# A change to a kernel

A Trainium2 kernel in raw Bass. Each change is traced through the code before it is run; then its result is given, and at the end why.

## The kernel

This version passes the check below.

~~~python
from contextlib import ExitStack
import concourse.bass as bass
from concourse import mybir
F32 = mybir.dt.float32
F32R = mybir.dt.float32r
I32 = mybir.dt.int32
ALU = mybir.AluOpType
ACT = mybir.ActivationFunctionType
P = 128
QUAD = 32
QUADS = P // QUAD
LOOKED_UP = [4, 6, 7, 8, 11, 12, 15, 20, 21]
ROWS_K = 125
def runs(features):
    out = []
    for n, f in enumerate(features):
        if out and out[-1][1] + out[-1][2] == f:
            out[-1][2] += 1
        else:
            out.append([n, f, 1])
    return out
def build_tower(nc, ids, ids_by_feature, dense_ctx_t, tables, W1, b1, W2, b2, W3, out):
    batch, FEATS = ids.shape
    D = tables[0].shape[1]
    TILES = batch // P
    CTX = dense_ctx_t.shape[0]
    H1, H2 = W2.shape
    H1C, H2C = H1 // P, H2 // P
    SLOTS = (FEATS - 1 + 1) // QUADS + 1
    MOVED_SLOTS = 3
    K_SLOTS = SLOTS - MOVED_SLOTS
    SHORT = QUADS * MOVED_SLOTS - 2
    GAP = QUAD - SHORT
    assert QUADS * 2 * MOVED_SLOTS - 2 <= GAP
    FIRST_SLOT = [1, 1, 0, 0]
    CTX_ROWS = CTX // 2
    assert CTX_ROWS <= SHORT
    gathered_features = [f for f in range(FEATS) if f not in LOOKED_UP]
    FGROUPS = [gathered_features[n:n + 4] for n in range(0, len(gathered_features), 4)]
    NFG = len(FGROUPS)
    NK = len(LOOKED_UP)
    CH = tables[LOOKED_UP[0]].shape[0] // ROWS_K
    SPRAY = 120
    RING = 3
    DVE_CH = CH - 1
    SG = QUADS
    UNITG = 8
    UNITS = P // (SG * UNITG)
    WIDTH = SG * (FEATS - 1)
    ROWS = QUAD * (SG - 1) + FEATS
    with ExitStack() as ctx:
        def sb(name, shape, dt=F32):
            return ctx.enter_context(nc.sbuf_tensor(name, shape, dt))
        def pb(name, shape):
            return ctx.enter_context(nc.psum_tensor(name, shape, F32))
        def sem(name):
            return ctx.enter_context(nc.semaphore(name))
        ids_sb = sb("ids_sb", [P, TILES, FEATS], I32)
        emb = sb("emb", [P, TILES, sum(map(len, FGROUPS)), D])
        embT = sb("embT", [P, TILES, P, QUAD])
        table = sb("table", [P, RING, CH, D])
        idrow = sb("idrow", [P, RING, batch], I32)
        idrel = sb("idrel", [P, 2, batch])
        hi = sb("hi", [P, 2, CH, D], F32R)
        lo = sb("lo", [P, 2, CH, D], F32R)
        onehot = sb("onehot", [P, 2, CH, batch], F32R)
        base_i = sb("base_i", [P, 1], I32)
        base_f = sb("base_f", [P, 1])
        pairs = sb("pairs", [P, 2, SLOTS, P])
        w1_sb = sb("w1_sb", [P, K_SLOTS, H1])
        w2_sb = sb("w2_sb", [P, H1C, H2])
        w3_sb = sb("w3_sb", [P, H2C])
        b1_sb = sb("b1_sb", [P, H1C])
        b2_sb = sb("b2_sb", [P, H2C])
        h1T = sb("h1T", [P, H1C, P])
        h2T = sb("h2T", [P, H2C, P])
        y_sb = sb("y_sb", [P, TILES])
        ident = sb("ident", [P, P])
        warm = sb("warm", [P, 1])
        chunk = sb("chunk", [P, 1])
        near = sb("near", [P, batch])
        tr_ps = pb("tr_ps", [P, 2, 4, P])
        gram_ps = pb("gram_ps", [P, 2, UNITG, P])
        acc = pb("acc", [P, 2, 4 * P])
        ids_loaded = sem("ids_loaded")
        table_loaded = [sem(f"table_loaded{r}") for r in range(RING)]
        gathered = [sem(f"gathered{g}") for g in range(NFG)]
        w1_zeroed = sem("w1_zeroed")
        pads_zeroed = sem("pads_zeroed")
        ident_zero = sem("ident_zero")
        ident_ready = sem("ident_ready")
        base_i_ready = sem("base_i_ready")
        base_f_ready = sem("base_f_ready")
        idrel_ready = sem("idrel_ready")
        near_ready = sem("near_ready")
        chunk_ready = sem("chunk_ready")
        weights_loaded = sem("weights_loaded")
        w1_loaded = sem("w1_loaded")
        onehot_by_dve = sem("onehot_by_dve")
        onehot_by_act = sem("onehot_by_act")
        hi_ready = sem("hi_ready")
        lo_ready = sem("lo_ready")
        looked_up = sem("looked_up")
        vectors_out = sem("vectors_out")
        transposed = sem("transposed")
        embT_by = [sem("embT_by_dve"), sem("embT_by_act")]
        gram_done = sem("gram_done")
        pairs_by_dve = sem("pairs_by_dve")
        pairs_by_act = sem("pairs_by_act")
        rows_moved = [sem("rows_moved0"), sem("rows_moved1")]
        pairs_zeroed = sem("pairs_zeroed")
        ctx_loaded = sem("ctx_loaded")
        h1_done = sem("h1_done")
        relu1_by_act = sem("relu1_by_act")
        relu1_by_dve = sem("relu1_by_dve")
        h2_done = sem("h2_done")
        relu2_by_act = sem("relu2_by_act")
        relu2_by_dve = sem("relu2_by_dve")
        y_done = sem("y_done")
        y_copied = sem("y_copied")
        stored = sem("stored")
        def tr(t, groups):
            return [("transposes", t, g) for g in groups] if t < TILES else []
        STEPS = tr(1, range(NK - 1 - NFG, NFG - 1)) + [("gram", 0, 0), ("gram", 0, 1)]
        STEPS += tr(1, [NFG - 1]) + [("gram", 0, 2), ("gram", 0, 3)]
        for t in range(1, TILES - 1):
            STEPS += [("gram", t, 0), ("gram", t, 1)] + tr(t + 1, [0]) + [("gram", t, 2), ("h1", t - 1, None)]
            STEPS += tr(t + 1, [1]) + [("h2", t - 1, None), ("gram", t, 3)] + tr(t + 1, [2]) + [("y", t - 1, None)]
            STEPS += tr(t + 1, range(3, NFG))
        t = TILES - 1
        STEPS += [("gram", t, u) for u in range(UNITS)]
        STEPS += [("h1", t - 1, None), ("h2", t - 1, None), ("h1", t, None), ("y", t - 1, None),
                  ("h2", t, None), ("y", t, None)]
        MOVES = QUADS
        IN_LOOKUPS = [(0, g) for g in range(NFG)] + [(1, g) for g in range(NK - 1 - NFG)]
        def tr_index(t, g):
            return t * NFG + g
        def h2_ps(t, m):
            return acc[:, m, 2 * P:3 * P] if t < TILES - 2 else gram_ps[:, 0, 4 * m, :]
        def y_ps(t):
            return acc[:, 1, 3 * P + t:3 * P + t + 1] if t < TILES - 2 else gram_ps[:, 1, 0, t:t + 1]
        block = ctx.enter_context(nc.Block())
        @block.sync
        def _(sp):
            def load_table(k):
                f, r = LOOKED_UP[k], k % RING
                if k >= RING:
                    sp.wait_ge(lo_ready, k - RING + 1)
                src = tables[f].rearrange("(k c) d -> k c d", c=CH)
                sp.dma_start(idrow[0:ROWS_K, r, :],
                             ids_by_feature[f].partition_broadcast(ROWS_K)).then_inc(table_loaded[r], 16)
                sp.dma_start(table[0:SPRAY, r, :, :], src[0:SPRAY, :, :]).then_inc(table_loaded[r], 16)
                sp.dma_start(table[SPRAY:ROWS_K, r, :, :], src[SPRAY:, :, :]).then_inc(table_loaded[r], 16)
            sp.dma_start(ids_sb[:, :, :], ids.rearrange("(p t) f -> p t f", t=TILES)).then_inc(ids_loaded, 16)
            for k in range(RING):
                load_table(k)
            def load_context(t):
                for q in range(2):
                    sp.dma_start(pairs[QUAD * q:QUAD * q + CTX_ROWS, t % 2, 0, :],
                                 dense_ctx_t[CTX_ROWS * q:CTX_ROWS * (q + 1), t, :]).then_inc(ctx_loaded, 16)
            sp.dma_start(b1_sb[:, :], b1).then_inc(weights_loaded, 16)
            sp.dma_start(b2_sb[:, :], b2).then_inc(weights_loaded, 16)
            sp.dma_start(w3_sb[:, :], W3).then_inc(weights_loaded, 16)
            for k in range(RING, NK):
                load_table(k)
            sp.wait_ge(w1_zeroed, 1)
            row = 0
            for j in range(1, FEATS):
                a, q = divmod(j + 1, QUADS)
                at = QUAD * q + (GAP if a < MOVED_SLOTS else 0)
                sp.dma_start(w1_sb[at:at + j, a if a < MOVED_SLOTS else a - MOVED_SLOTS, :],
                             W1[row:row + j, :]).then_inc(w1_loaded, 16)
                row += j
            for q in range(2):
                sp.dma_start(w1_sb[QUAD * q + GAP:QUAD * q + GAP + CTX_ROWS, 0, :],
                             W1[row:row + CTX_ROWS, :]).then_inc(w1_loaded, 16)
                row += CTX_ROWS
            sp.dma_start(w2_sb[:, :, :], W2.rearrange("(c k) n -> k c n", k=P)).then_inc(weights_loaded, 16)
            sp.wait_ge(pairs_zeroed, 1)
            load_context(0)
            load_context(1)
            for t in range(TILES):
                sp.wait_ge(pairs_by_dve, UNITS * (t + 1))
                sp.wait_ge(pairs_by_act, UNITS * (t + 1))
                sp.wait_ge(ctx_loaded, 16 * 2 * min(t + 2, TILES))
                for q in range(QUADS):
                    sp.dma_start(pairs[QUAD * q + GAP:QUAD * (q + 1), t % 2, MOVED_SLOTS:2 * MOVED_SLOTS, :],
                                 pairs[QUAD * q:QUAD * q + SHORT, t % 2, 0:MOVED_SLOTS, :]).then_inc(rows_moved[t % 2], 16)
                if t + 2 < TILES:
                    sp.wait_ge(rows_moved[t % 2], 16 * MOVES * (t // 2 + 1))
                    load_context(t + 2)
            sp.wait_ge(y_copied, 2)
            sp.dma_start(out.rearrange("(p t) o -> p (t o)", t=TILES), y_sb[:, :]).then_inc(stored, 16)
            sp.wait_ge(stored, 16)
        @block.gpsimd
        def _(pool):
            nc.gpsimd.iota(base_i[:, :], pattern=[[0, 1]], base=0, channel_multiplier=-CH).then_inc(base_i_ready, 1)
            nc.gpsimd.memset(ident[:, :], 0.0).then_inc(ident_zero, 1)
            pool.wait_ge(ident_zero, 1)
            nc.gpsimd.affine_select(out=ident[:, :], in_=ident[:, :], compare_op=ALU.not_equal, fill=1.0,
                                    base=0, pattern=[[-1, P]], channel_multiplier=1).then_inc(ident_ready, 1)
            nc.gpsimd.memset(w1_sb[:, :, :], 0.0).then_inc(w1_zeroed, 1)
            pool.wait_ge(ids_loaded, 16)
            for t in range(TILES):
                n = 0
                for g, group in enumerate(FGROUPS):
                    if t > 0:
                        pool.wait_ge(gathered[g], 16 * len(group) * t)
                    for f in group:
                        pool.indirect_dma_start(emb[:, t, n, :], None, tables[f],
                                                bass.IndirectOffsetOnAxis(ids_sb[:, t, f:f + 1], 0),
                                                ).then_inc(gathered[g], 16)
                        n += 1
        @block.tensor
        def _(pe):
            def transposes(t, g):
                n = tr_index(t, g)
                pe.wait_ge(gathered[g], 16 * len(FGROUPS[g]) * (t + 1))
                if n >= 2:
                    pe.wait_ge(embT_by[n % 2], n // 2)
                first = sum(map(len, FGROUPS[:g]))
                for k in range(len(FGROUPS[g])):
                    last = nc.tensor.transpose(tr_ps[:, n % 2, k, :], emb[:, t, first + k, :], ident[:, :])
                last.then_inc(transposed, 1)
            def look_up(k):
                b = k % 2
                pe.wait_ge(hi_ready, k + 1)
                if k >= 2:
                    pe.wait_ge(vectors_out, k - 1)
                for c in range(CH):
                    if c < DVE_CH:
                        pe.wait_ge(onehot_by_dve, DVE_CH * k + c + 1)
                    else:
                        pe.wait_ge(onehot_by_act, k + 1)
                    nc.tensor.matmul(acc[:, b, :], hi[0:ROWS_K, b, c, :], onehot[0:ROWS_K, b, c, :],
                                     start=(c == 0), stop=False)
                pe.wait_ge(lo_ready, k + 1)
                for c in range(CH):
                    last = nc.tensor.matmul(acc[:, b, :], lo[0:ROWS_K, b, c, :], onehot[0:ROWS_K, b, c, :],
                                            start=False, stop=(c == CH - 1))
                last.then_inc(looked_up, 1)
            def gram(t, n):
                if n == 0:
                    groups = tr_index(t + 1, 0)
                    pe.wait_ge(embT_by[0], -(-groups // 2))
                    pe.wait_ge(embT_by[1], groups // 2)
                u = UNITS * t + n
                if u >= 2:
                    pe.wait_ge(pairs_by_dve, u - 1)
                    pe.wait_ge(pairs_by_act, u - 1)
                vectors = embT[:, t, :, :].rearrange("d p f -> d (p f)")
                for g in range(UNITG):
                    p0 = SG * (UNITG * n + g)
                    last = nc.tensor.matmul(gram_ps[0:ROWS, u % 2, g, 0:WIDTH], vectors[:, QUAD * p0:QUAD * p0 + ROWS],
                                            embT[:, t, p0:p0 + SG, 1:FEATS], start=True, stop=True)
                last.then_inc(gram_done, 1)
            def h1(t):
                pe.wait_ge(pairs_by_dve, UNITS * (t + 1))
                pe.wait_ge(pairs_by_act, UNITS * (t + 1))
                pe.wait_ge(w1_loaded, 16 * (FEATS + 1))
                pe.wait_ge(rows_moved[t % 2], 16 * MOVES * (t // 2 + 1))
                for n in range(H1C):
                    for a in range(K_SLOTS):
                        last = nc.tensor.matmul(acc[:, n // 2, P * (n % 2):P * (n % 2 + 1)],
                                                w1_sb[:, a, P * n:P * (n + 1)], pairs[:, t % 2, a + MOVED_SLOTS, :],
                                                start=(a == 0), stop=(a == K_SLOTS - 1))
                    if n % 2 == 1:
                        last.then_inc(h1_done, 1)
            def h2(t):
                pe.wait_ge(weights_loaded, 16 * 4)
                pe.wait_ge(relu1_by_act, t + 1)
                pe.wait_ge(relu1_by_dve, t + 1)
                if t >= TILES - 2:
                    pe.wait_ge(pairs_by_dve, UNITS * TILES)
                    pe.wait_ge(pairs_by_act, UNITS * TILES)
                for m in range(H2C):
                    for c in range(H1C):
                        last = nc.tensor.matmul(h2_ps(t, m), w2_sb[:, c, P * m:P * (m + 1)], h1T[:, c, :],
                                                start=(c == 0), stop=(c == H1C - 1))
                    last.then_inc(h2_done, 1)
            def y(t):
                pe.wait_ge(relu2_by_act, t + 1)
                pe.wait_ge(relu2_by_dve, t + 1)
                for m in range(H2C):
                    last = nc.tensor.matmul(y_ps(t), h2T[:, m, :], w3_sb[:, m:m + 1],
                                            start=(m == 0), stop=(m == H2C - 1))
                last.then_inc(y_done, 1)
            pe.wait_ge(ident_ready, 1)
            for k in range(NK):
                if k >= 1:
                    transposes(*IN_LOOKUPS[k - 1])
                look_up(k)
            pe.wait_ge(vectors_out, NK)
            pe.wait_ge(pads_zeroed, 1)
            for kind, t, arg in STEPS:
                if kind == "transposes":
                    transposes(t, arg)
                elif kind == "gram":
                    gram(t, arg)
                elif kind == "h1":
                    h1(t)
                elif kind == "h2":
                    h2(t)
                else:
                    y(t)
        def move_pairs(copy, t, n, s):
            view = gram_ps[QUAD * s:QUAD * s + FEATS, (UNITS * t + n) % 2, :, :]
            p0 = SG * UNITG * n
            for q in range(QUADS):
                a = FIRST_SLOT[q]
                col = (FEATS - 1) * s + QUADS * a + q - 2
                src = view[:, :, col:col + QUADS * (SLOTS - 1 - a) + 1:QUADS]
                dst = pairs[QUAD * q:QUAD * q + FEATS, t % 2, a:SLOTS, p0 + s:p0 + SG * UNITG:SG]
                last = copy(dst.rearrange("r a g -> r g a"), src)
            return last
        def move_vectors(copy, t, g):
            for k, f, n in runs(FGROUPS[g]):
                last = copy(embT[:, t, :, f:f + n],
                            tr_ps[:, tr_index(t, g) % 2, k:k + n, :].rearrange("d f p -> d p f"))
            return last
        @block.vector
        def _(dve):
            def transposes(t, g):
                if tr_index(t, g) % 2 == 0:
                    dve.wait_ge(transposed, tr_index(t, g) + 1)
                    move_vectors(nc.vector.tensor_copy, t, g).then_inc(embT_by[0], 1)
            nc.vector.memset(chunk[:, :], -float(CH - 1)).then_inc(chunk_ready, 1)
            dve.wait_ge(base_i_ready, 1)
            nc.vector.tensor_copy(base_f[:, :], base_i[:, :]).then_inc(base_f_ready, 1)
            nc.vector.memset(pairs[:, :, 0, :], 0.0)
            nc.vector.memset(pairs[:, :, SLOTS - 1, :], 0.0).then_inc(pairs_zeroed, 1)
            nc.vector.memset(embT[:, :, :, FEATS:QUAD], 0.0).then_inc(pads_zeroed, 1)
            for k in range(NK):
                r, b = k % RING, k % 2
                dve.wait_ge(idrel_ready, k + 1)
                if k >= 2:
                    dve.wait_ge(looked_up, k - 1)
                for c in range(DVE_CH):
                    nc.vector.tensor_scalar(onehot[0:ROWS_K, b, c, :], idrel[0:ROWS_K, b, :], float(c), None,
                                            ALU.is_equal).then_inc(onehot_by_dve, 1)
                dve.wait_ge(hi_ready, k + 1)
                nc.vector.tensor_tensor(lo[0:ROWS_K, b, :, :], table[0:ROWS_K, r, :, :], hi[0:ROWS_K, b, :, :],
                                        ALU.subtract).then_inc(lo_ready, 1)
                if k >= 2:
                    transposes(*IN_LOOKUPS[k - 2])
            transposes(*IN_LOOKUPS[NK - 2])
            for kind, t, arg in STEPS:
                if kind == "transposes":
                    transposes(t, arg)
                elif kind == "gram":
                    if t >= 2 and arg == 0:
                        dve.wait_ge(h1_done, 2 * (t - 1))
                    dve.wait_ge(gram_done, UNITS * t + arg + 1)
                    for s in (0, 1):
                        last = move_pairs(nc.vector.tensor_copy, t, arg, s)
                    last.then_inc(pairs_by_dve, 1)
                elif kind == "h1":
                    dve.wait_ge(weights_loaded, 16 * 4)
                    dve.wait_ge(h1_done, 2 * t + 2)
                    for n in (2, 3):
                        last = nc.vector.tensor_scalar(h1T[:, n, :], acc[:, 1, P * (n % 2):P * (n % 2 + 1)],
                                                       b1_sb[:, n:n + 1], 0.0, ALU.add, ALU.max)
                    last.then_inc(relu1_by_dve, 1)
                elif kind == "h2":
                    dve.wait_ge(h2_done, 2 * t + 2)
                    nc.vector.tensor_scalar(h2T[:, 1, :], h2_ps(t, 1), b2_sb[:, 1:2], 0.0,
                                            ALU.add, ALU.max).then_inc(relu2_by_dve, 1)
            dve.wait_ge(y_done, TILES)
            n = TILES - 2
            nc.vector.tensor_copy(y_sb[:, n:TILES], gram_ps[:, 1, 0, n:TILES]).then_inc(y_copied, 1)
            nc.vector.tensor_copy(y_sb[:, 0:n], acc[:, 1, 3 * P:3 * P + n]).then_inc(y_copied, 1)
        @block.scalar
        def _(act):
            def transposes(t, g):
                if tr_index(t, g) % 2 == 1:
                    act.wait_ge(transposed, tr_index(t, g) + 1)
                    move_vectors(nc.scalar.copy, t, g).then_inc(embT_by[1], 1)
            def vectors(k):
                act.wait_ge(looked_up, k + 1)
                nc.scalar.copy(embT[:, :, :, LOOKED_UP[k]],
                               acc[:, k % 2, :].rearrange("d (t p) -> d t p", t=TILES)).then_inc(vectors_out, 1)
            act.wait_ge(chunk_ready, 1)
            nc.scalar.activation(warm[:, :], chunk[:, :], ACT.Square)
            act.wait_ge(base_f_ready, 1)
            for k in range(NK):
                r, b = k % RING, k % 2
                act.wait_ge(table_loaded[r], 16 * 3 * (k // RING + 1))
                if k >= 2:
                    act.wait_ge(looked_up, k - 1)
                nc.scalar.activation(idrel[0:ROWS_K, b, :], idrow[0:ROWS_K, r, :], ACT.Identity,
                                     bias=base_f[0:ROWS_K, :]).then_inc(idrel_ready, 1)
                nc.scalar.copy(hi[0:ROWS_K, b, :, :], table[0:ROWS_K, r, :, :]).then_inc(hi_ready, 1)
                act.wait_ge(idrel_ready, k + 1)
                nc.scalar.activation(near[0:ROWS_K, :], idrel[0:ROWS_K, b, :], ACT.Square,
                                     bias=chunk[0:ROWS_K, :]).then_inc(near_ready, 1)
                act.wait_ge(near_ready, k + 1)
                nc.scalar.activation(onehot[0:ROWS_K, b, CH - 1, :], near[0:ROWS_K, :], ACT.Relu,
                                     bias=1.0, scale=-1.0).then_inc(onehot_by_act, 1)
                if k >= 1:
                    vectors(k - 1)
                if k >= 2:
                    transposes(*IN_LOOKUPS[k - 2])
            transposes(*IN_LOOKUPS[NK - 2])
            vectors(NK - 1)
            for kind, t, arg in STEPS:
                if kind == "transposes":
                    transposes(t, arg)
                elif kind == "gram":
                    if t >= 2 and arg == 0:
                        act.wait_ge(h1_done, 2 * (t - 1))
                    act.wait_ge(gram_done, UNITS * t + arg + 1)
                    for s in (2, 3):
                        last = move_pairs(nc.scalar.copy, t, arg, s)
                    last.then_inc(pairs_by_act, 1)
                elif kind == "h1":
                    act.wait_ge(weights_loaded, 16 * 4)
                    act.wait_ge(h1_done, 2 * t + 1)
                    for n in (0, 1):
                        last = nc.scalar.activation(h1T[:, n, :], acc[:, 0, P * n:P * (n + 1)], ACT.Relu,
                                                    bias=b1_sb[:, n:n + 1])
                    last.then_inc(relu1_by_act, 1)
                elif kind == "h2":
                    act.wait_ge(h2_done, 2 * t + 1)
                    nc.scalar.activation(h2T[:, 0, :], h2_ps(t, 0), ACT.Relu,
                                         bias=b2_sb[:, 0:1]).then_inc(relu2_by_act, 1)
def kernel(**inputs):
    import numpy as np
    import concourse.bacc as bacc
    from concourse.bass_utils import run_bass_kernel_spmd
    ids, ctx = inputs["ids"], inputs["dense_ctx"]
    tiles = ids.shape[0] // P
    laid = {
        "ids": ids,
        "ids_by_feature": ids.reshape(P, tiles, -1).transpose(2, 1, 0).reshape(-1, ids.shape[0]),
        "ctx_t": ctx.reshape(P, tiles, -1).transpose(2, 1, 0),
        "W1": inputs["W_top1"],
        "b1": inputs["b_top1"].reshape(-1, P).T,
        "W2": inputs["W_top2"],
        "b2": inputs["b_top2"].reshape(-1, P).T,
        "W3": inputs["W_top3"].reshape(-1, P).T,
    }
    feats = ids.shape[1]
    for f in range(feats):
        laid[f"tbl_{f}"] = inputs[f"tbl_{f}"]
    nc = bacc.Bacc("TRN2", target_bir_lowering=False, num_devices=1)
    arrays, aps = {}, {}
    for name, a in laid.items():
        a = np.ascontiguousarray(a)
        arrays[f"in_{name}"] = a
        aps[name] = nc.dram_tensor(f"in_{name}", a.shape, mybir.dt.from_np(a.dtype), kind="ExternalInput").ap()
    out = nc.dram_tensor("out_y", (ids.shape[0], 1), F32, kind="ExternalOutput").ap()
    build_tower(nc, aps["ids"], aps["ids_by_feature"], aps["ctx_t"], [aps[f"tbl_{f}"] for f in range(feats)],
                aps["W1"], aps["b1"], aps["W2"], aps["b2"], aps["W3"], out)
    r = run_bass_kernel_spmd(nc, [arrays], core_ids=[0])
    return r.results[0]["out_y"]
~~~

## The check

Each version is built for the chip and then run in the instruction-level simulator with its race detector on. The run must end, and the outputs must be finite and agree with the reference within bounds. A version can fail by a data race, a semaphore race, a deadlock, NaN or inf, wrong values, a read of memory that it has not written, or a refusal by the build. The simulator fills memory that was never written with NaN and refuses most reads of bytes that still belong to an earlier tile.

## Change 1, to the kernel above

~~~diff
--- before.py
+++ after.py
@@ -42,12 +42,13 @@
     CH = tables[LOOKED_UP[0]].shape[0] // ROWS_K
     SPRAY = 120
     RING = 3
+    WARM = 12
     DVE_CH = CH - 1
     SG = QUADS
     UNITG = 8
     UNITS = P // (SG * UNITG)
     WIDTH = SG * (FEATS - 1)
-    ROWS = QUAD * (SG - 1) + FEATS
+    ROWS = QUAD * (SG - 1) + FEATS - 1
     with ExitStack() as ctx:
         def sb(name, shape, dt=F32):
             return ctx.enter_context(nc.sbuf_tensor(name, shape, dt))
@@ -125,8 +126,8 @@
         STEPS += tr(1, [NFG - 1]) + [("gram", 0, 2), ("gram", 0, 3)]
         for t in range(1, TILES - 1):
             STEPS += [("gram", t, 0), ("gram", t, 1)] + tr(t + 1, [0]) + [("gram", t, 2), ("h1", t - 1, None)]
-            STEPS += tr(t + 1, [1]) + [("h2", t - 1, None), ("gram", t, 3)] + tr(t + 1, [2]) + [("y", t - 1, None)]
-            STEPS += tr(t + 1, range(3, NFG))
+            STEPS += tr(t + 1, [1]) + [("h2", t - 1, None)] + tr(t + 1, [2]) + [("y", t - 1, None)]
+            STEPS += tr(t + 1, range(3, NFG)) + [("gram", t, 3)]
         t = TILES - 1
         STEPS += [("gram", t, u) for u in range(UNITS)]
         STEPS += [("h1", t - 1, None), ("h2", t - 1, None), ("h1", t, None), ("y", t - 1, None),
@@ -135,10 +136,16 @@
         IN_LOOKUPS = [(0, g) for g in range(NFG)] + [(1, g) for g in range(NK - 1 - NFG)]
         def tr_index(t, g):
             return t * NFG + g
+        def h1_ps(t, n):
+            if t < TILES - 1:
+                return acc[:, n // 2, P * (n % 2):P * (n % 2 + 1)]
+            return acc[:, n, 0:P] if n < 2 else gram_ps[:, 1, 4 * (n - 2), :]
         def h2_ps(t, m):
             return acc[:, m, 2 * P:3 * P] if t < TILES - 2 else gram_ps[:, 0, 4 * m, :]
         def y_ps(t):
-            return acc[:, 1, 3 * P + t:3 * P + t + 1] if t < TILES - 2 else gram_ps[:, 1, 0, t:t + 1]
+            return acc[:, 0, 3 * P + t:3 * P + t + 1] if t < TILES - 2 else tr_ps[:, 0, 0, t:t + 1]
+        def h1_read(t, n):
+            return H1C * t + (n + 1 if t == TILES - 1 else 2 * (n // 2 + 1))
         block = ctx.enter_context(nc.Block())
         @block.sync
         def _(sp):
@@ -240,6 +247,9 @@
                                             start=False, stop=(c == CH - 1))
                 last.then_inc(looked_up, 1)
             def gram(t, n):
+                if t == 0 and n == 0:
+                    pe.wait_ge(vectors_out, NK)
+                    pe.wait_ge(pads_zeroed, 1)
                 if n == 0:
                     groups = tr_index(t + 1, 0)
                     pe.wait_ge(embT_by[0], -(-groups // 2))
@@ -261,37 +271,39 @@
                 pe.wait_ge(rows_moved[t % 2], 16 * MOVES * (t // 2 + 1))
                 for n in range(H1C):
                     for a in range(K_SLOTS):
-                        last = nc.tensor.matmul(acc[:, n // 2, P * (n % 2):P * (n % 2 + 1)],
+                        last = nc.tensor.matmul(h1_ps(t, n),
                                                 w1_sb[:, a, P * n:P * (n + 1)], pairs[:, t % 2, a + MOVED_SLOTS, :],
                                                 start=(a == 0), stop=(a == K_SLOTS - 1))
-                    if n % 2 == 1:
-                        last.then_inc(h1_done, 1)
+                    last.then_inc(h1_done, 1)
             def h2(t):
                 pe.wait_ge(weights_loaded, 16 * 4)
-                pe.wait_ge(relu1_by_act, t + 1)
-                pe.wait_ge(relu1_by_dve, t + 1)
                 if t >= TILES - 2:
                     pe.wait_ge(pairs_by_dve, UNITS * TILES)
                     pe.wait_ge(pairs_by_act, UNITS * TILES)
-                for m in range(H2C):
-                    for c in range(H1C):
+                for c in range(H1C):
+                    if t < TILES - 2 and c == 0:
+                        pe.wait_ge(relu1_by_act, 2 * t + 2)
+                        pe.wait_ge(relu1_by_dve, 2 * t + 2)
+                    elif t >= TILES - 2:
+                        pe.wait_ge(relu1_by_act if c < 2 else relu1_by_dve, 2 * t + c % 2 + 1)
+                    for m in range(H2C):
                         last = nc.tensor.matmul(h2_ps(t, m), w2_sb[:, c, P * m:P * (m + 1)], h1T[:, c, :],
                                                 start=(c == 0), stop=(c == H1C - 1))
-                    last.then_inc(h2_done, 1)
+                        if c == H1C - 1:
+                            last.then_inc(h2_done, 1)
             def y(t):
-                pe.wait_ge(relu2_by_act, t + 1)
-                pe.wait_ge(relu2_by_dve, t + 1)
                 for m in range(H2C):
+                    pe.wait_ge((relu2_by_act, relu2_by_dve)[m], t + 1)
                     last = nc.tensor.matmul(y_ps(t), h2T[:, m, :], w3_sb[:, m:m + 1],
                                             start=(m == 0), stop=(m == H2C - 1))
                 last.then_inc(y_done, 1)
             pe.wait_ge(ident_ready, 1)
+            for _ in range(WARM):
+                nc.tensor.matmul(tr_ps[:, 1, 0, :], ident[:, :], ident[:, :], start=True, stop=True)
             for k in range(NK):
                 if k >= 1:
                     transposes(*IN_LOOKUPS[k - 1])
                 look_up(k)
-            pe.wait_ge(vectors_out, NK)
-            pe.wait_ge(pads_zeroed, 1)
             for kind, t, arg in STEPS:
                 if kind == "transposes":
                     transposes(t, arg)
@@ -304,13 +316,13 @@
                 else:
                     y(t)
         def move_pairs(copy, t, n, s):
-            view = gram_ps[QUAD * s:QUAD * s + FEATS, (UNITS * t + n) % 2, :, :]
+            view = gram_ps[QUAD * s:QUAD * s + FEATS - 1, (UNITS * t + n) % 2, :, :]
             p0 = SG * UNITG * n
             for q in range(QUADS):
                 a = FIRST_SLOT[q]
                 col = (FEATS - 1) * s + QUADS * a + q - 2
                 src = view[:, :, col:col + QUADS * (SLOTS - 1 - a) + 1:QUADS]
-                dst = pairs[QUAD * q:QUAD * q + FEATS, t % 2, a:SLOTS, p0 + s:p0 + SG * UNITG:SG]
+                dst = pairs[QUAD * q:QUAD * q + FEATS - 1, t % 2, a:SLOTS, p0 + s:p0 + SG * UNITG:SG]
                 last = copy(dst.rearrange("r a g -> r g a"), src)
             return last
         def move_vectors(copy, t, g):
@@ -349,26 +361,25 @@
                     transposes(t, arg)
                 elif kind == "gram":
                     if t >= 2 and arg == 0:
-                        dve.wait_ge(h1_done, 2 * (t - 1))
+                        dve.wait_ge(h1_done, H1C * (t - 1))
                     dve.wait_ge(gram_done, UNITS * t + arg + 1)
                     for s in (0, 1):
                         last = move_pairs(nc.vector.tensor_copy, t, arg, s)
                     last.then_inc(pairs_by_dve, 1)
                 elif kind == "h1":
                     dve.wait_ge(weights_loaded, 16 * 4)
-                    dve.wait_ge(h1_done, 2 * t + 2)
                     for n in (2, 3):
-                        last = nc.vector.tensor_scalar(h1T[:, n, :], acc[:, 1, P * (n % 2):P * (n % 2 + 1)],
-                                                       b1_sb[:, n:n + 1], 0.0, ALU.add, ALU.max)
-                    last.then_inc(relu1_by_dve, 1)
+                        dve.wait_ge(h1_done, h1_read(t, n))
+                        nc.vector.tensor_scalar(h1T[:, n, :], h1_ps(t, n), b1_sb[:, n:n + 1], 0.0,
+                                                ALU.add, ALU.max).then_inc(relu1_by_dve, 1)
                 elif kind == "h2":
                     dve.wait_ge(h2_done, 2 * t + 2)
                     nc.vector.tensor_scalar(h2T[:, 1, :], h2_ps(t, 1), b2_sb[:, 1:2], 0.0,
                                             ALU.add, ALU.max).then_inc(relu2_by_dve, 1)
             dve.wait_ge(y_done, TILES)
             n = TILES - 2
-            nc.vector.tensor_copy(y_sb[:, n:TILES], gram_ps[:, 1, 0, n:TILES]).then_inc(y_copied, 1)
-            nc.vector.tensor_copy(y_sb[:, 0:n], acc[:, 1, 3 * P:3 * P + n]).then_inc(y_copied, 1)
+            nc.vector.tensor_copy(y_sb[:, n:TILES], tr_ps[:, 0, 0, n:TILES]).then_inc(y_copied, 1)
+            nc.vector.tensor_copy(y_sb[:, 0:n], acc[:, 0, 3 * P:3 * P + n]).then_inc(y_copied, 1)
         @block.scalar
         def _(act):
             def transposes(t, g):
@@ -407,18 +418,17 @@
                     transposes(t, arg)
                 elif kind == "gram":
                     if t >= 2 and arg == 0:
-                        act.wait_ge(h1_done, 2 * (t - 1))
+                        act.wait_ge(h1_done, H1C * (t - 1))
                     act.wait_ge(gram_done, UNITS * t + arg + 1)
                     for s in (2, 3):
                         last = move_pairs(nc.scalar.copy, t, arg, s)
                     last.then_inc(pairs_by_act, 1)
                 elif kind == "h1":
                     act.wait_ge(weights_loaded, 16 * 4)
-                    act.wait_ge(h1_done, 2 * t + 1)
                     for n in (0, 1):
-                        last = nc.scalar.activation(h1T[:, n, :], acc[:, 0, P * n:P * (n + 1)], ACT.Relu,
-                                                    bias=b1_sb[:, n:n + 1])
-                    last.then_inc(relu1_by_act, 1)
+                        act.wait_ge(h1_done, h1_read(t, n))
+                        nc.scalar.activation(h1T[:, n, :], h1_ps(t, n), ACT.Relu,
+                                             bias=b1_sb[:, n:n + 1]).then_inc(relu1_by_act, 1)
                 elif kind == "h2":
                     act.wait_ge(h2_done, 2 * t + 1)
                     nc.scalar.activation(h2T[:, 0, :], h2_ps(t, 0), ACT.Relu,
~~~

### Trace

1. Hunks in diff order.
- `WARM = 12` is new. `ROWS` drops by one partition, which touches the `gram_ps` output.
- STEPS: `("gram", t, 3)` moves to the end of the body for t = 1..TILES-2.
- `h1_ps` and `h1_read` are new. `y_ps` moves to `acc[:, 0, ...]` and `tr_ps[:, 0, 0, ...]`.
- The waits on `vectors_out` and `pads_zeroed` move into `gram(0, 0)`.
- `h1_done` counts once per chunk. `h2` swaps its loops and splits its waits. `y` splits its waits.
- Twelve warm matmuls go into `tr_ps[:, 1, 0, :]`.
- `move_pairs` moves FEATS-1 rows.
- DVE and ACT thresholds on `h1_done` change, and `relu1_by_*` count 2 per tile. The final copies read the new places.

2. Sizes. `acc[:, b, :]` has 4*P columns and receives `batch` columns, so batch = 512 and TILES = 4. Chunks (0,1) and (2,3) give H1C = 4, and H2C = 2. `move_pairs` at q=3, s=3 must stay within WIDTH, and `STEPS` must continue where `IN_LOOKUPS` ends. FEATS = 27 fits both: SLOTS = 7, K_SLOTS = 4, NFG = 5, NK = 9. PSUM has `tr_ps` 2 banks, `gram_ps` 4 (two per slot) and `acc` 2, which is all 8.

3. Does one row fewer lose a pair? Pair (i, j) has i < j <= 26, so i <= 25, which is 26 rows. ROWS = 96 + 26 = 122. The view for s=3 is partitions 96..121, inside the written 0..121. Largest column: 26*3 + 24 + 3 - 2 = 103 < WIDTH = 104.

4. Is row 26 of `pairs` now unwritten where `h1` reads it? `h1` reads slots 3..6 on all 128 partitions. In slots 3..5 the DMA writes rows GAP=22..31 of each quadrant, and move_pairs writes 0..25. In slot 6 rows 26..31 come from `memset(pairs[:, :, SLOTS - 1, :], 0.0)`. That memset precedes every `pairs_by_dve` increment on DVE, and PE waits on those. Weight rows there are zero too. The DMA source is rows 0..9 of slots 0..2, which are all still written. No NaN enters.

5. Warm matmuls: `ident` is complete after `ident_ready`. Output is tr_ps slot 1. Its next writer is transposes index 1 on the same engine, and the Trainium skill's TensorE page states that MATMULs start and complete in program order. No other engine reads slot 1 before `transposed` reaches 2. Each has start=True, and so does not depend on old bits.

6. Moved waits. The first STEPS entry is transposes(1, 3), index 8, slot 0, with wait `embT_by[0] >= 4` (indices 0,2,4,6). It needs neither vectors nor pads. Next is gram(0,0), which takes both waits before reading `embT`. The first write to `acc` after look-ups is h1(0), later than gram(0,0), so ACT's reads of acc are finished.

7. New order, t=1: gram 0, gram 1, tr(2,0), gram 2, h1(0), tr(2,1), h2(0), tr(2,2), y(0), tr(2,3), tr(2,4), gram 3. DVE and ACT walk the same list. gram(1,3) has u=7 and waits for 6, met by u=5's move. tr(2,2), index 12, waits `embT_by[0] >= 6`, met after index 10. At t=2 gram(2,0) wants 15 groups, 8 and 7, all issued. DVE at gram(2,0) wants h1_done >= 4, which h1(0) supplied. h1(1) wants pairs 8 and rows_moved[1] 64; SP gets there once gram(1,3) is moved, which depends on no later PE step. At t=3 gram(3,0) on DVE and ACT wants h1_done >= 8, given by h1(1) in t=2. No cycle appears.

8. Reuse of `pairs`: h1_done = 4(t-1) means all of h1(t-2) completed, and that followed its `rows_moved` wait. So the DMA reads and the matmul reads of tile t-2 are both over before tile t's moves.

9. acc banks for t = 0, 1. h1 chunks 0,1 go to bank acc0 and 2,3 to acc1. `h1_read` gives 4t+2 for ACT and 4t+4 for DVE, so ACT reads acc0 only once PE has moved to acc1. h2 at c=0 waits 2t+2 on both relu counters, covering both banks. Its interleaved m groups lie in different banks, so neither start clears the other's bits. ACT reads acc0 at h2_done 2t+1 while the last m=1 matmul writes acc1.

10. Does y collide with the DVE's read of acc1? y(t) now writes `acc[:, 0, 3P+t]`. Its m=0 matmul waits `relu2_by_act >= t+1`, after ACT has read acc0. DVE may still read acc1, a different bank; m=1 waits for DVE. The later h1(t+1) follows both waits. Later starts in acc0 clear bits and not data, and columns 384 and 385 are never rewritten, so y(0) and y(1) survive.

11. Tail: h1(2) uses acc0/acc1 after y(1). h2(2) waits pairs 16, then writes gram slot 0, groups 0 and 4, two separate banks. Waits are act 5, act 6, dve 5, dve 6; increments for tile 2 are exactly 5 and 6. DVE or ACT may still read acc meanwhile, in other banks.

12. h1(3): outputs are acc0, acc1, gram[1,0] and gram[1,4], four banks. Acc readers ended by the relu1 waits 6 and 6 in h2(2); gram slot 1 readers ended by pairs 16. `h1_read` gives 13, 14, 15, 16, so each read trails PE by one bank. Concurrent relu of h2(2) reads gram slot 0, untouched here. `h1T` chunks for tile 3 are written after h1_done 13 and up, behind h2(2) in PE order.

13. y(2) writes tr_ps slot 0, column 2. Slot 0's last reader is index 18 on DVE, the tenth even index, and gram(3,0) waited `embT_by[0] >= 10`. Then h2(3) rewrites gram slot 0: y(2) had waited relu2 act 3 and dve 3, so its readers are gone. Its waits 7, 8, 7, 8 match, while DVE still reads gram slot 1. `h2T` for tile 3 is written after h2_done 7 or 8, behind y(2). y(3) starts in tr_ps bank 0 and clears only bits, keeping column 2.

14. Final copies wait y_done 4 and read `tr_ps[:, 0, 0, 2:4]` and `acc[:, 0, 384:386]`, both written there under the new `y_ps`. ACT's last reads precede y(3) through relu2_by_act 4. y_copied reaches 2, as SP wants.

15. Operand legality: the relus take one PSUM input and write SBUF. Matmul outputs are 128 or 1 columns wide, each in one bank. Each counter changed here has one incrementing engine, which finishes in order, so no wait is met by a different increment.

16. Weighing: no fault followed from any place. The riskiest new access is PE's y write into acc bank 0 between the relus of h2; `pe.wait_ge((relu2_by_act, relu2_by_dve)[m], t + 1)` together with the bank change closes it. The forecast is a pass.

Verdict before the run: it passes the check (chance of passing: 91 in 100).

### Result

The version passed the check.

## Why change 1 passed

A near version failed with a data race:

~~~text
PsumBankConflict: PSUM bank conflict (core 0): PE WRITE(acc) and the earlier DVE READ(acc) both use PSUM bank 7, partitions 0-31, and nothing orders them: the earlier instruction is DVE instruction #146 and engine PE is only synchronized with DVE instructions through #145.
[cut]
~~~

From that version to this one:

~~~diff
--- before.py
+++ after.py
@@ -144,5 +144,5 @@
             return acc[:, m, 2 * P:3 * P] if t < TILES - 2 else gram_ps[:, 0, 4 * m, :]
         def y_ps(t):
-            return acc[:, 1, 3 * P + t:3 * P + t + 1] if t < TILES - 2 else tr_ps[:, 0, 0, t:t + 1]
+            return acc[:, 0, 3 * P + t:3 * P + t + 1] if t < TILES - 2 else tr_ps[:, 0, 0, t:t + 1]
         def h1_read(t, n):
             return H1C * t + (n + 1 if t == TILES - 1 else 2 * (n // 2 + 1))
@@ -380,5 +380,5 @@
             n = TILES - 2
             nc.vector.tensor_copy(y_sb[:, n:TILES], tr_ps[:, 0, 0, n:TILES]).then_inc(y_copied, 1)
-            nc.vector.tensor_copy(y_sb[:, 0:n], acc[:, 1, 3 * P:3 * P + n]).then_inc(y_copied, 1)
+            nc.vector.tensor_copy(y_sb[:, 0:n], acc[:, 0, 3 * P:3 * P + n]).then_inc(y_copied, 1)
         @block.scalar
         def _(act):
~~~

The easiest place to break is `y`, which no longer waits for both engines at the start. Its m=0 matmul now waits only for `relu2_by_act`, through `pe.wait_ge((relu2_by_act, relu2_by_dve)[m], t + 1)`. At that point the DVE may still be reading `h2_ps(t, 1)`, which for t = 0 and 1 is `acc[:, 1, 2 * P:3 * P]`.

This version sends `y` to `acc[:, 0, 3 * P + t:3 * P + t + 1]`. The only other reader of that bank at the time is ACT, on `h2_ps(t, 0)`, and the m=0 wait covers it.

The near version kept `y` in `acc[:, 1, ...]`. Its message names a PE write and an earlier DVE read of `acc`, both in bank 7, with PE synchronized one DVE instruction short (#145 against #146). With `tr_ps` in two banks, `gram_ps` in four and `acc` in two, bank 7 fits `acc[:, 1]`. The DVE instruction is likely the h2 relu; the message does not name it further. Different columns do not help: the PSUM skill page says that two engines in one bank and quadrant at once collide. In the passing kernel before the change `y` also used `acc[:, 1, ...]`, and there `pe.wait_ge(relu2_by_dve, t + 1)` stood before both matmuls. The final copy follows `y` to `acc[:, 0, ...]` and reads the columns it wrote.

The trace in hindsight. The forecast was right, and by the real cause: step 10 decided it, asking whether `y` meets the DVE's read and closing it with the bank change and the split wait. Step 15 has one false count: "Matmul outputs are 128 or 1 columns wide". The gram matmul, whose `ROWS` this change alters, writes `WIDTH` = 4 * 26 = 104 columns; it still lies within one bank. The look-up matmuls, unchanged here, write `batch` = 512 columns, one full bank. The other recounted numbers hold. FEATS = 27 and TILES = 4 in step 2 were inferred by fit, since the input shapes are not printed. The pass settles, for the simulator, the moved gram entry, the tail's bank reuse and the dropped row; a run on the chip is not run.

To carry over. When a wait on two engines is split so that the first matmul waits for only one, check that this matmul's output bank is not one the other engine may still be reading, even at other columns.
